# A change to a kernel

A Trainium2 kernel in raw Bass for eight cores. Each change is traced through the code before it is run; then its result is given, and at the end why.

## The inputs

From the reference program:

~~~python
kernel_name = 'mk_prb_d1_jaxref_1024_ba21f0'
def setup_inputs(seed: int = 0):
    np.random.seed(seed)
    _w = jnp.asarray
    def _L0_attn_setup():
        import jax, jax.numpy as jnp
        import numpy as np
        D_MODEL = 1024
        N_HEADS = 16
        HEAD_DIM = D_MODEL // N_HEADS
        ROPE_BASE = 10000.0
        def _rope_tables(T, dtype=jnp.float32):
            half = HEAD_DIM // 2
            inv_freq = 1.0 / ROPE_BASE ** (jnp.arange(0, HEAD_DIM, 2, dtype=jnp.float32) / HEAD_DIM)
            t = jnp.arange(T, dtype=jnp.float32)
            freqs = jnp.einsum('i,j->ij', t, inv_freq)
            return (jnp.cos(freqs).astype(dtype), jnp.sin(freqs).astype(dtype))
        def _apply_rotary(x, cos, sin):
            B, T, H, D = x.shape
            xr = x.reshape(B, T, H, D // 2, 2)
            x0, x1 = (xr[..., 0], xr[..., 1])
            c = cos[None, :, None, :]
            s = sin[None, :, None, :]
            out = jnp.stack([x0 * c - x1 * s, x0 * s + x1 * c], axis=-1)
            return out.reshape(B, T, H, D)
        key = jax.random.key(seed)
        ks = jax.random.split(key, 5)
        x = jax.random.normal(ks[0], (4, 1024, D_MODEL), dtype=jnp.float32)
        init = 1.0 / np.sqrt(D_MODEL)
        Wq = jax.random.uniform(ks[1], (D_MODEL, D_MODEL), jnp.float32, -init, init)
        Wk = jax.random.uniform(ks[2], (D_MODEL, D_MODEL), jnp.float32, -init, init)
        Wv = jax.random.uniform(ks[3], (D_MODEL, D_MODEL), jnp.float32, -init, init)
        Wo = jax.random.uniform(ks[4], (D_MODEL, D_MODEL), jnp.float32, -init, init)
        return {'x': x, 'Wq': Wq, 'Wk': Wk, 'Wv': Wv, 'Wo': Wo}
    _L0_attn_in = _L0_attn_setup()
    def _L0_ffn_setup():
        import jax, jax.numpy as jnp
        import numpy as np
        EMB_DIM = 1024
        HIDDEN = int(2 / 3 * 4 * EMB_DIM)
        NUM_EXPERTS = 8
        TOP_K = 2
        B, S = (4, 1024)
        key = jax.random.key(seed)
        ks = jax.random.split(key, 5)
        sc = 1.0 / np.sqrt(EMB_DIM)
        sh = 1.0 / np.sqrt(HIDDEN)
        return {'x': jax.random.normal(ks[0], (B, S, EMB_DIM), dtype=jnp.float32), 'Wg': jax.random.normal(ks[1], (NUM_EXPERTS, EMB_DIM), dtype=jnp.float32) * sc, 'W1': jax.random.normal(ks[2], (NUM_EXPERTS, HIDDEN, EMB_DIM), dtype=jnp.float32) * sc, 'W2': jax.random.normal(ks[3], (NUM_EXPERTS, HIDDEN, EMB_DIM), dtype=jnp.float32) * sc, 'W3': jax.random.normal(ks[4], (NUM_EXPERTS, EMB_DIM, HIDDEN), dtype=jnp.float32) * sh}
    _L0_ffn_in = _L0_ffn_setup()
    _d = {
        "L0_attn_x": _L0_attn_in["x"],
        "L0_attn_Wq": _L0_attn_in["Wq"],
        "L0_attn_Wk": _L0_attn_in["Wk"],
        "L0_attn_Wv": _L0_attn_in["Wv"],
        "L0_attn_Wo": _L0_attn_in["Wo"],
        "L0_ffn_Wg": _L0_ffn_in["Wg"],
        "L0_ffn_W1": _L0_ffn_in["W1"],
        "L0_ffn_W2": _L0_ffn_in["W2"],
        "L0_ffn_W3": _L0_ffn_in["W3"],
    }
    _x0 = _d["L0_attn_x"]
    _d["L0_attn_x"] = jax.random.normal(jax.random.fold_in(jax.random.key(seed), 1), (8, 2048, 1024), dtype=_x0.dtype)
    del _x0
    return _d
~~~

## The kernel

This version passes the check below. Parts that the changes do not touch are left out, as marked.

~~~python
import contextlib
import numpy as np
import concourse.bacc as bacc
import concourse.bass as bass
import concourse.mybir as mybir
from concourse.bass_utils import run_bass_kernel_spmd
F32 = mybir.dt.float32
BF16 = mybir.dt.bfloat16
I32 = mybir.dt.int32
AF = mybir.ActivationFunctionType
ALU = mybir.AluOpType
AX = mybir.AxisListType
T = 2048
D = 1024
KC = 8
NB = 16
NT = 4
NHP = 8
E = 8
HCH = 22
EPS = 1e-5
SCALE = 0.125
NBLK = 39
SLOTS = NBLK * 128
NPAIR = 20
NGRP = 5
HG = ((0, 6), (6, 12), (12, 17), (17, 22))
NQUAD = 10
AO = 0
QHS = 16384
KHS = 18432
VH = (20480, 22528)
PRB = (24576, 33792)
ATT = 26624
WQB, WQSB, WKB, WKSB = 28672, 29696, 30720, 31744
WVB = 32768
POOLB_N = 35840
RT1, RT2 = 0, 512
DIAG = 2048
A_XN = 0
A_PB = 32768
A_ARF = 104448
A_CSB = 113920
A_XG = 122112
A_XNF = 122112
A_XNR = 130304
A_RT = 163072
A_TMP = 201984
A_KEEP = 210176
A_END = 212800
A_XW = 65536
A_RES = 73728
A_SIL = 65536
A_HID = 67584
A_HST = 201984
A_W3 = (72960, 0)
A_HQ = 49152
A_RS0 = 67584
A_CMB = 72960
def n_groups(q):
    return (q + 4) // 4
def n_chunks(q):
    return ((q + 1) * 128 + 511) // 512
def quad_blocks(q):
    return range(q * 4, min(q * 4 + 4, NBLK))
GROUPS_HP = sum(2 * n_groups(q) for q in range(NB))
CHUNKS_HP = sum(2 * n_chunks(q) for q in range(NB))
UNITS_HP = 2 * NB
NPAIRS = HCH * NPAIR
NUNIT = 8 * NBLK
def build_nc():
    nc = bacc.Bacc("TRN2", target_bir_lowering=False)
    dt = nc.dram_tensor
    x_in = dt("x", [T, D], F32, kind="ExternalInput").ap()
    wq_l = dt("wq_l", [NHP, 128, 1024], F32, kind="ExternalInput").ap()
    wqs_l = dt("wqs_l", [NHP, 128, 1024], F32, kind="ExternalInput").ap()
    wk_l = dt("wk_l", [NHP, 128, 1024], F32, kind="ExternalInput").ap()
    wks_l = dt("wks_l", [NHP, 128, 1024], F32, kind="ExternalInput").ap()
    wv_r = dt("wv_r", [NHP, 128, 1024], F32, kind="ExternalInput").ap()
    wo_r = dt("wo_r", [NHP, 128, 1024], F32, kind="ExternalInput").ap()
    wg_r = dt("wg_r", [128, 64], F32, kind="ExternalInput").ap()
    w12_l = dt("w12_l", [HCH, KC, 128, 2048], F32, kind="ExternalInput").ap()
    w3_l = dt("w3_l", [2, HCH, 128, 4096], F32, kind="ExternalInput").ap()
    ct_in = dt("ct", [128, T], F32, kind="ExternalInput").ap()
    st_in = dt("st", [128, T], F32, kind="ExternalInput").ap()
    i128_in = dt("i128", [128, 128], F32, kind="ExternalInput").ap()
    trineg_in = dt("trineg", [128, 128], F32, kind="ExternalInput").ap()
    rc_in = dt("rc", [128, 560], F32, kind="ExternalInput").ap()
    out = dt("out", [T, D], F32, kind="ExternalOutput").ap()
    xg = dt("xg", [SLOTS, D], BF16).ap()
    hid_d = dt("hid_d", [HCH, 128, SLOTS], BF16).ap()
    y_d = [dt(f"y_d{h}", [SLOTS, 512], F32).ap() for h in range(2)]
    res_d = dt("res_d", [T, D], F32).ap()
    w3_b = dt("w3_b", [2, HCH, 128, 4096], BF16).ap()
    with contextlib.ExitStack() as ctx:
        en = ctx.enter_context
        base = (nc.sbuf_base + 31) // 32 * 32
        en(nc.sbuf_tensor("arena", [128, A_END], mybir.dt.uint8))
        def at(name, shape, dtype, off):
            return nc.alloc_sbuf_tensor_at(name, shape, dtype, offset=base + off)
        xn = at("xn", [128, KC * T], BF16, A_XN)
# ... lines 102 to 112 left out
        zt = at("zt", [128, D], BF16, A_XNR + 32768 + 12 * 544 + 2240 + 768 + 512)
        xgT = at("xgT", [128, KC * SLOTS], BF16, A_XG)
        i128f = at("i128f", [128, 128], F32, A_TMP)
        trineg = at("trineg_s", [128, 128], F32, A_TMP + 512)
        dgb = at("dgb", [128, 256], BF16, A_TMP + 1024)
        stat = at("stat", [128, 64], F32, A_TMP + 1536)
        wgr = at("wgr", [128, 64], F32, A_TMP + 1792)
        i128b = at("i128b", [128, 128], BF16, A_KEEP)
        gts = at("gts", [128, 64], F32, A_KEEP + 256)
        slots = at("slots", [128, 32], I32, A_KEEP + 512)
        tab = at("tab", [128, 64], I32, A_KEEP + 640)
        wo_off = [A_PB + WQB * 2 + i * 2048 for i in range(5)] + [A_CSB + i * 2048 for i in range(3)]
        wo = [at(f"wo{i}", [128, D], BF16, wo_off[i]) for i in range(NHP)]
        xw = [at(f"xw{i}", [128, D], F32, A_XW + i * 4096) for i in range(2)]
        rs = [at(f"rs{i}", [128, D], F32, A_RES + i * 4096) for i in range(2)]
        w12 = [[at(f"w12_{s}_{k}", [128, 2048], BF16, (s * KC + k) * 4096) for k in range(KC)]
               for s in range(2)]
        sil = [at(f"sil{i}", [128, 256], F32, A_SIL + i * 1024) for i in range(2)]
        hid = [at(f"hid{i}", [128, 256], BF16, A_HID + i * 512) for i in range(4)]
        hst = [at(f"hst{i}", [128, 1024], BF16, A_HST + i * 2048) for i in range(2)]
        w3 = [[at(f"w3_{s}_{c}", [128, 4096], BF16, A_W3[s] + c * 8192) for c in range(6)]
              for s in range(2)]
        hq = [at(f"hq{i}", [128, 6 * 512], BF16, A_HQ + i * 6144) for i in range(3)]
        yac = at("yac", [128, NBLK * 512], F32, A_XG)
        ya = [at(f"ya{i}", [128, 512], F32, A_TMP + i * 2048) for i in range(2)]
        yb = [at(f"yb{i}", [128, 512], F32, A_TMP + 4096 + i * 2048) for i in range(2)]
# ... lines 139 to 142 left out
        pp = en(nc.psum_tensor("pp", [128, 4096], F32))
        def sem(n):
            return en(nc.semaphore(n))
# ... lines 146 to 153 left out
        d_w12 = (sem("d_w120"), sem("d_w121"))
        d_hst = (sem("d_hst0"), sem("d_hst1"))
# ... lines 156 to 167 left out
        v_var, v_rstd, v_xn, v_xnf = sem("v_var"), sem("v_rstd"), sem("v_xn"), sem("v_xnf")
        v_mask, v_dm, v_rt = sem("v_mask"), sem("v_dm"), sem("v_rt")
        a_sd, a_xnr, a_xn, a_e2 = sem("a_sd"), sem("a_xnr"), sem("a_xn"), sem("a_e2")
        p_xt, p_gate, p_rank = sem("p_xt"), sem("p_gate"), sem("p_rank")
        p_qk, p_v, p_sc, p_tr, p_pv, p_wo = (sem("p_qk"), sem("p_v"), sem("p_sc"),
                                             sem("p_tr"), sem("p_pv"), sem("p_wo"))
        v_rope, v_diag, v_dgb, v_cast, v_wo = (sem("v_rope"), sem("v_diag"), sem("v_dgb"),
                                               sem("v_cast"), sem("v_wo"))
        a_v, a_exp, a_ao = sem("a_v"), sem("a_exp"), sem("a_ao")
        p_h, p_tp, a_sil, a_ev, v_hid = sem("p_h"), sem("p_tp"), sem("a_sil"), sem("a_ev"), sem("v_hid")
        p_y, v_y, v_cmb = sem("p_y"), sem("v_y"), sem("v_cmb")
        block = en(nc.Block())
        xn_kt = xn[:].rearrange("p (k t) -> p k t", k=KC)
        xgT_ks = xgT[:].rearrange("p (k t) -> p k t", k=KC)
        yac_jn = yac[:].rearrange("p (j n) -> p j n", j=NBLK)
        gate_ps = pp[:, 3584:3712]
        rank_ps = pp[:, 3840:3976]
        @block.sync
        def _(e):
# ... lines 187 to 199 left out
            e.wait_ge(p_gate, NB)
            e.wait_ge(v_rt, 2)
            for r in range(8):
                e.dma_start_transpose(xgT_ks[:, :, r * 624:(r + 1) * 624],
# ... lines 204 to 211 left out
                    e.dma_start(xw[b % 2][:],
                                x_in[(b + 2) * 128:(b + 3) * 128, :]).then_inc(d_xw[b % 2], 16)
            for c in range(HCH):
                for gi in range(NGRP):
                    g = c * NGRP + gi
                    w = min(1024, SLOTS - gi * 1024)
                    e.wait_ge(a_ev, g + 1)
                    e.dma_start(hid_d[c, :, gi * 1024:gi * 1024 + w],
                                hst[g % 2][:, 0:w]).then_inc(d_hst[g % 2], 16)
                if c == 2:
                    e.wait_ge(d_res[0], 16 * NB // 2)
                    e.wait_ge(d_res[1], 16 * NB // 2)
                    e.wait_ge(d_cv[0], 16 * HG[0][1])
                    for cc in range(HG[0][1]):
                        e.dma_start(w3[0][cc][:], w3_b[0, cc]).then_inc(d_w3[0], 16)
            e.wait_ge(p_h, NPAIRS)
            e.wait_ge(d_hst[0], 16 * HCH * NGRP // 2)
            e.wait_ge(d_hst[1], 16 * HCH * NGRP // 2)
            e.wait_ge(d_xgT, 16 * 8)
            n_quad = 0
            for h in range(2):
                for c0, c1 in HG:
                    for q in range(NQUAD):
                        w = len(quad_blocks(q)) * 128
                        ring = n_quad % 3
                        if n_quad >= 3:
                            po = n_quad - 3
                            e.wait_ge(p_y, (po // NQUAD) * NBLK + min((po % NQUAD) * 4 + 4, NBLK))
                        hv = hq[ring][:].rearrange("p (c t) -> p c t", c=6)
                        e.dma_start(hv[:, 0:c1 - c0, 0:w],
# ... lines 242 to 249 left out
        def _(e):
            e.memset(zt[:], 0.0).then_inc(g_zero, 1)
            e.dma_start(csb[:, 0:T], ct_in).then_inc(c_ct, 16)
            e.dma_start(csb[:, T:2 * T], st_in).then_inc(c_st, 16)
            e.dma_start(i128b[:], i128_in).then_inc(c_i128b, 16)
            for hp in range(NHP):
                if hp == 0:
# ... lines 257 to 268 left out
                if hp == 0:
                    e.wait_ge(v_rt, 1)
                    e.wait_ge(d_zero, 16 * NBLK)
                    for b in range(NB):
                        for k in range(2):
                            e.indirect_dma_start(
                                xg[:, :], bass.IndirectOffsetOnAxis(ap=slots[:, k * NB + b:k * NB + b + 1], axis=0),
                                xnr[:, b * D:(b + 1) * D], None).then_inc(d_scat, 16)
                for m in range(hp * 6, min(hp * 6 + 6, 2 * HCH)):
                    h, c = m // HCH, m % HCH
                    gh = sum(c >= c1 for _, c1 in HG)
                    e.dma_start(w3_b[h, c], w3_l[h, c]).then_inc(d_cv[h * 4 + gh], 16)
            e.wait_ge(p_v, 4 * NHP)
            e.wait_ge(p_qk, 16 * NHP)
            for i in range(5):
                e.dma_start(wo[i][:], wo_r[i]).then_inc(d_wo, 16)
            for k in range(KC):
                e.dma_start(w12[0][k][:], w12_l[0, k]).then_inc(d_w12[0], 16)
            e.wait_ge(v_rope, NHP * NT)
            for i in range(5, NHP):
                e.dma_start(wo[i][:], wo_r[i]).then_inc(d_wo, 16)
            e.wait_ge(p_wo, 2 * NB)
            for c in range(1, HCH):
                if c >= 2:
                    e.wait_ge(p_h, NPAIR * (c - 1))
                for k in range(KC):
                    e.dma_start(w12[c % 2][k][:], w12_l[c, k]).then_inc(d_w12[c % 2], 16)
            e.wait_ge(d_y, 16 * NQUAD)
            e.wait_ge(a_ev, HCH * NGRP)
            for i in range(2):
                e.wait_ge(d_hst[i], 16 * HCH * NGRP // 2)
            for tb in range(NB):
                if tb >= 2:
                    e.wait_ge(d_out[tb % 2], 16 * (tb // 2))
                e.indirect_dma_start(ya[tb % 2][:], None, y_d[0][:, :], bass.IndirectOffsetOnAxis(
                    ap=slots[:, tb:tb + 1], axis=0)).then_inc(d_g[tb % 2], 16)
                e.indirect_dma_start(yb[tb % 2][:], None, y_d[0][:, :], bass.IndirectOffsetOnAxis(
                    ap=slots[:, NB + tb:NB + tb + 1], axis=0)).then_inc(d_g[tb % 2], 16)
            e.wait_ge(p_y, 7 * NBLK)
            e.wait_ge(d_y, 16 * 2 * NQUAD)
            for tb in range(NB):
                if tb >= 8:
                    e.wait_ge(d_out2[tb % 8], 16)
                e.indirect_dma_start(ya2[tb % 8][:], None, y_d[1][:, :], bass.IndirectOffsetOnAxis(
                    ap=slots[:, tb:tb + 1], axis=0)).then_inc(d_g2[tb % 8], 16)
                e.indirect_dma_start(yb2[tb % 8][:], None, y_d[1][:, :], bass.IndirectOffsetOnAxis(
                    ap=slots[:, NB + tb:NB + tb + 1], axis=0)).then_inc(d_g2[tb % 8], 16)
        @block.tensor
        def _(e):
            e.wait_ge(c_i128f, 16)
            e.wait_ge(c_wgr, 16)
            def gate(b):
                e.wait_ge(v_xnf, b + 1)
                for kc in range(KC):
                    r = e.matmul(pp[:, 3584 + b * 8:3592 + b * 8],
                                 xnf[b % 2][:, kc * 128:(kc + 1) * 128],
                                 wgr[:, kc * 8:(kc + 1) * 8], start=kc == 0, stop=kc == KC - 1)
                r.then_inc(p_gate, 1)
# ... lines 327 to 343 left out
                             rcs[:, 432:560],
                             rt[0][:, b * 8:(b + 1) * 8].unsqueeze(1).to_broadcast([128, NB - b, 8]),
                             start=False, stop=b == NB - 1)
            r.then_inc(p_rank, 1)
            e.wait_ge(a_xn, NB)
            e.wait_ge(v_xnf, NB)
            reg_e = [e.alloc_register(f"blk{i}") for i in range(NBLK)]
            n_chunk, n_group = 0, 0
            bank_group = {4: 0, 5: 0}
            def second_half(hp, q, a, unit, n_group):
                e.wait_ge(v_dgb, unit + 1)
                for g in range(n_groups(q)):
                    bank = 4 + g % 2
                    if bank_group[bank]:
                        e.wait_ge(v_cast, bank_group[bank])
                    for j in range(min(4, q + 1 - g * 4)):
                        kb = g * 4 + j
                        r = e.matmul(pp[:, bank * 512 + j * 128:bank * 512 + (j + 1) * 128],
                                     pb[:, PRB[a] + kb * 128:PRB[a] + (kb + 1) * 128],
                                     dgb[:, a * 128:(a + 1) * 128], start=True, stop=True)
                    r.then_inc(p_tr, 1)
                    n_group += 1
                    bank_group[bank] = n_group
                e.wait_ge(v_cast, n_group)
                if a == 0 and hp * NB + q > 0:
                    e.wait_ge(a_ao, hp * NB + q)
                reg = 3072 + (q % 2) * 128
                vb = VH[hp % 2]
                for kb in range(q + 1):
                    r = e.matmul(pp[64 * a:64 * a + 64, reg:reg + 128],
                                 pb[:, vb + kb * 128 + 64 * a:vb + kb * 128 + 64 * a + 64],
                                 pb[:, ATT + kb * 128:ATT + (kb + 1) * 128],
                                 start=kb == 0, stop=kb == q,
                                 tile_position=(0, 64) if a else None)
                r.then_inc(p_pv, 1)
                return n_group
            for hp in range(NHP):
# ... lines 381 to 412 left out
                for qb in range(NB):
                    for a in range(2):
# ... lines 415 to 420 left out
                        for c in range(n_chunks(qb)):
                            w = min(512, (qb + 1) * 128 - c * 512)
                            e.matmul(pp[:, sb0 + c * 512:sb0 + c * 512 + w],
                                     pb[64 * a:64 * a + 64, QHS + qb * 128:QHS + (qb + 1) * 128],
# ... lines 425 to 427 left out
                            n_group = second_half(hp, (qb * 2 + a - 1) // 2, (a + 1) % 2,
                                                  unit - 1, n_group)
                n_group = second_half(hp, NB - 1, 1, (hp + 1) * UNITS_HP - 1, n_group)
                if hp == 0:
                    e.wait_ge(v_rt, 2)
                    for i in range(NBLK):
                        e.reg_load(reg_e[i], tab[0:1, i:i + 1])
            e.wait_ge(a_ao, NHP * NB)
            e.wait_ge(d_wo, 16 * NHP)
            for b in range(NB):
                for n in range(2):
                    k = b * 2 + n
                    bank = 6 + k % 2
# ... lines 441 to 445 left out
                                     wo[hp][:, n * 512:(n + 1) * 512],
                                     start=hp == 0, stop=hp == NHP - 1)
                    r.then_inc(p_wo, 1)
            e.wait_ge(d_xgT, 16 * 8)
            e.wait_ge(a_exp, NHP * UNITS_HP)
            e.wait_ge(v_cast, n_group)
            def transposes(n):
                c, pi = n // NPAIR, n % NPAIR
                g = n // 4
                if pi % 4 == 0 and g >= 2:
                    e.wait_ge(a_ev, g - 1)
                e.wait_ge(v_hid, n + 1)
                tp = pp[:, (4 + g % 2) * 512:(5 + g % 2) * 512].bitcast(BF16)
                for j in range(min(2, NBLK - pi * 2)):
                    o = (pi % 4) * 256 + j * 128
                    r = e.transpose(tp[:, o:o + 128], hid[n % 4][:, j * 128:(j + 1) * 128], i128b[:])
                r.then_inc(p_tp, 1)
            for n in range(NPAIRS):
                c, pi = n // NPAIR, n % NPAIR
                if pi == 0:
                    e.wait_ge(d_w12[c % 2], 16 * KC * (c // 2 + 1))
                if n >= 4:
                    e.wait_ge(v_hid, n - 3)
                for j in range(min(2, NBLK - pi * 2)):
                    i = pi * 2 + j
                    v = e.snap(reg_e[i], min_val=0, max_val=1792)
                    for k in range(KC):
                        e.compute_val(v * 2 + (base + ((c % 2) * KC + k) * 4096))
                    po = (n % 4) * 512 + j * 256
                    for k in range(KC):
                        r = e.matmul(pp[:, po:po + 256],
                                     xgT[:, k * SLOTS + i * 128:k * SLOTS + (i + 1) * 128],
                                     w12[c % 2][k][:, bass.ds(v, 256)],
                                     start=k == 0, stop=k == KC - 1)
                r.then_inc(p_h, 1)
                if n >= 2:
                    transposes(n - 2)
            transposes(NPAIRS - 2)
            transposes(NPAIRS - 1)
            e.wait_ge(a_ev, HCH * NGRP)
            e.wait_ge(v_hid, NPAIRS)
            for h in range(2):
                for gh, (c0, c1) in enumerate(HG):
                    s = h * 4 + gh
                    n_prev = sum(HG[t % 4][1] - HG[t % 4][0] for t in range(s % 2, s + 1, 2))
                    e.wait_ge(d_w3[s % 2], 16 * n_prev)
                    for q in range(NQUAD):
                        n_quad = s * NQUAD + q
                        e.wait_ge(d_hq[n_quad % 3], 16 * (n_quad // 3 + 1))
                        for i in quad_blocks(q):
                            u = s * NBLK + i
                            if u >= 6:
                                e.wait_ge(v_y, u - 5)
                            v = e.snap(e.snap(reg_e[i], min_val=0, max_val=1792) * 2)
                            for c in range(c1 - c0):
                                e.compute_val(v * 2 + (base + A_W3[s % 2] + c * 8192))
                            bank = u % 6
                            for c in range(c1 - c0):
                                ho = c * 512 + (i % 4) * 128
                                r = e.matmul(pp[:, bank * 512:(bank + 1) * 512],
                                             hq[n_quad % 3][:, ho:ho + 128],
                                             w3[s % 2][c][:, bass.ds(v, 512)],
                                             start=c == 0, stop=c == c1 - c0 - 1)
                            r.then_inc(p_y, 1)
        @block.scalar
        def _(e):
            def rows(b):
                e.wait_ge(v_xn, b + 1)
                e.copy(xnr[:, b * D:(b + 1) * D], xt[b][:]).then_inc(a_xnr, 1)
            def cols(b):
                e.wait_ge(v_xnf, b + 1)
                e.copy(xn_kt[:, :, b * 128:(b + 1) * 128],
                       xnf[b % 2][:].rearrange("p (k t) -> p k t", k=KC)).then_inc(a_xn, 1)
            for g in range(4):
                e.wait_ge(v_var, g + 1)
# ... lines 521 to 532 left out
            for hp in range(NHP):
                for g4 in range(4):
# ... lines 535 to 538 left out
                    vo = VH[hp % 2] + g4 * 512
                    e.copy(pb[:, vo:vo + 512], pp[:, bank * 512:(bank + 1) * 512]).then_inc(a_v, 1)
                for qb in range(NB):
                    for a in range(2):
# ... lines 543 to 552 left out
                        e.activation(pb[:, PRB[a] + qb * 128:PRB[a] + (qb + 1) * 128],
                                     arf[:, DIAG + a * 128:DIAG + (a + 1) * 128], AF.Exp,
                                     bias=stat[:, s + 1:s + 2], scale=SCALE,
                                     accum_out=stat[:, s + 3:s + 4]).then_inc(a_exp, 1)
                        if a == 0 and qb > 0:
                            q = qb - 1
                            reg = 3072 + (q % 2) * 128
                            e.wait_ge(p_pv, unit)
                            e.copy(pb[:, AO + hp * T + q * 128:AO + hp * T + (q + 1) * 128],
                                   pp[:, reg:reg + 128]).then_inc(a_ao, 1)
                q = NB - 1
                reg = 3072 + (q % 2) * 128
                e.wait_ge(p_pv, (hp + 1) * UNITS_HP)
                e.copy(pb[:, AO + hp * T + q * 128:AO + hp * T + (q + 1) * 128],
                       pp[:, reg:reg + 128]).then_inc(a_ao, 1)
            def evict(g):
                w = min(1024, SLOTS - (g % NGRP) * 1024)
                e.wait_ge(p_tp, g * 4 + 4)
                if g >= 2:
                    e.wait_ge(d_hst[g % 2], 16 * (g // 2))
                tp = pp[:, (4 + g % 2) * 512:(5 + g % 2) * 512].bitcast(BF16)
                e.copy(hst[g % 2][:, 0:w], tp[:, 0:w]).then_inc(a_ev, 1)
            e.wait_ge(v_wo, 2 * NB)
            for n in range(NPAIRS):
                w = min(2, NBLK - (n % NPAIR) * 2)
                e.wait_ge(p_h, n + 1)
                if n >= 2:
                    e.wait_ge(v_hid, n - 1)
                hv = pp[:, (n % 4) * 512:(n % 4) * 512 + 512].rearrange("p (j s) -> p j s", j=2)
                e.activation(sil[n % 2][:].rearrange("p (j s) -> p j s", j=2)[:, 0:w, :],
                             hv[:, 0:w, 0:128], AF.Silu).then_inc(a_sil, 1)
                if n % 4 == 1 and n >= 5:
                    evict(n // 4 - 1)
            evict(HCH * NGRP - 1)
            def store_y(h, q):
                blks = quad_blocks(q)
                e.wait_ge(v_y, (h * 4 + 3) * NBLK + blks[-1] + 1)
                e.dma_start(y_d[h][blks[0] * 128:(blks[-1] + 1) * 128, :]
                            .rearrange("(j p) n -> p j n", p=128),
                            yac_jn[:, blks[0]:blks[-1] + 1, :]).then_inc(d_y, 16)
            def load_w3(i):
                h, (c0, c1) = i // 4, HG[i % 4]
                e.wait_ge(d_cv[i], 16 * (c1 - c0))
                for cc in range(c0, c1):
                    e.dma_start(w3[i % 2][cc - c0][:], w3_b[h, cc]).then_inc(d_w3[i % 2], 16)
            e.wait_ge(p_h, NPAIRS)
            e.wait_ge(a_ev, HCH * NGRP)
            for i in range(2):
                e.wait_ge(d_hst[i], 16 * HCH * NGRP // 2)
            load_w3(1)
            for i in range(2, 5):
                e.wait_ge(p_y, (i - 1) * NBLK)
                load_w3(i)
            for q in range(NQUAD):
                store_y(0, q)
            e.wait_ge(p_y, 4 * NBLK)
            load_w3(5)
            for tb in range(NB):
                if tb == 8:
                    e.wait_ge(p_y, 5 * NBLK)
                    load_w3(6)
                if tb >= 2:
# ... lines 615 to 618 left out
            for tb in (14, 15):
                e.wait_ge(v_cmb, tb + 1)
                e.dma_start(out[tb * 128:(tb + 1) * 128, 0:512], ya[tb % 2][:]).then_inc(d_out[tb % 2], 16)
            e.wait_ge(p_y, 6 * NBLK)
            load_w3(7)
            e.wait_ge(p_y, 7 * NBLK)
            for tb in range(8):
                e.dma_start(rb2[tb][:], res_d[tb * 128:(tb + 1) * 128, 512:1024]).then_inc(d_rb2[tb], 16)
# ... lines 627 to 635 left out
        def _(e):
            n_step = 0
            def step(r):
                nonlocal n_step
                n_step += 1
                r.then_inc(v_step, 1)
                e.wait_ge(v_step, n_step)
            mv = lnst[:, 0:32].rearrange("p (b s) -> p b s", s=2)
            def stats(g):
                e.wait_ge(d_x[g], 16 * 4)
                for b in range(g * 4, g * 4 + 4):
                    e.bn_stats(bns[:, b * 12:b * 12 + 6], xt[b][:, 0:512])
                    r = e.bn_stats(bns[:, b * 12 + 6:b * 12 + 12], xt[b][:, 512:1024])
                step(r)
                for b in range(g * 4, g * 4 + 4):
                    r = e.bn_aggr(lnst[:, b * 2:b * 2 + 2], bns[:, b * 12:b * 12 + 12])
                step(r)
                e.tensor_scalar(lnst[:, 48 + g * 4:52 + g * 4], mv[:, g * 4:g * 4 + 4, 1], EPS, None,
                                ALU.add).then_inc(v_var, 1)
            def norm(g):
                e.wait_ge(a_sd, g + 1)
                step(e.reciprocal(lnst[:, 64 + g * 4:68 + g * 4], lnst[:, 32 + g * 4:36 + g * 4]))
                step(e.scalar_tensor_tensor(lnst[:, 80 + g * 4:84 + g * 4], mv[:, g * 4:g * 4 + 4, 0],
                                            -1.0, lnst[:, 64 + g * 4:68 + g * 4], ALU.mult, ALU.mult))
                for b in range(g * 4, g * 4 + 4):
                    e.tensor_scalar(xt[b][:], xt[b][:], lnst[:, 64 + b:65 + b], lnst[:, 80 + b:81 + b],
                                    ALU.mult, ALU.add).then_inc(v_xn, 1)
            def gather_cols(b):
                e.wait_ge(p_xt, b + 1)
                if b >= 2:
                    e.wait_ge(p_gate, b - 1)
                    e.wait_ge(a_xn, b - 1)
                o = (b % 2) * 1024
                e.tensor_copy(xnf[b % 2][:], pp[:, o:o + 1024]).then_inc(v_xnf, 1)
            stats(0)
            for g in range(4):
# ... lines 672 to 674 left out
                for b in range(g * 4, g * 4 + 4):
                    gather_cols(b)
            def be(i):
                return rt[i][:, 0:128].rearrange("p (b e) -> p b e", e=8)
            def cb(a):
                return a.unsqueeze(2).to_broadcast([128, NB, 8])
            lg, oh1, oh2, ta, tb_ = be(1), be(2), be(3), be(4), be(5)
# ... lines 682 to 709 left out
            step(e.memset(st8[:, 32:40], 0.0))
            step(e.tensor_tensor_scan(st8[:, 8:16], st8[:, 24:32], st8[:, 0:8], 0.0, ALU.mult, ALU.add))
            step(e.tensor_tensor(st8[:, 16:24], st8[:, 8:16], st8[:, 0:8], ALU.subtract))
            step(e.scalar_tensor_tensor(be(4), st8[:, 16:24].unsqueeze(1).to_broadcast([128, NB, 8]),
                                        128.0, be(7), ALU.mult, ALU.add))
            e.tensor_tensor(be(5), oh1, be(4), ALU.mult)
            step(e.tensor_tensor(be(10), oh2, be(4), ALU.mult))
            e.reduce_sum(rt[6][:, 48:64], be(5), axis=AX.X)
            step(e.reduce_sum(rt[6][:, 64:80], be(10), axis=AX.X))
            e.tensor_copy(slots[:], rt[6][:, 48:80]).then_inc(v_rt, 1)
            gt = rt[11][0:1, 0:40]
            step(e.memset(gt, 0.0))
            for ex in range(1, E):
                step(e.scalar_tensor_tensor(gt[:, 0:NBLK], rcs[0:1, 256:256 + NBLK], st8[0:1, 16 + ex:17 + ex],
                                            gt[:, 0:NBLK], ALU.is_ge, ALU.add))
            e.tensor_scalar(tab[0:1, 0:NBLK], gt[:, 0:NBLK], 256.0, None, ALU.mult).then_inc(v_rt, 1)
            e.wait_ge(a_e2, 1)
            step(e.tensor_scalar(gts[:, 48:64], gts[:, 32:48], 1.0, None, ALU.add))
            step(e.reciprocal(gts[:, 0:16], gts[:, 48:64]))
            step(e.tensor_tensor(gts[:, 16:32], gts[:, 32:48], gts[:, 0:16], ALU.mult))
            e.wait_ge(v_rt, 2)
            e.wait_ge(c_ct, 16)
            e.wait_ge(c_st, 16)
# ... lines 733 to 737 left out
            r1, r2 = arf[:, RT1:RT1 + 512], arf[:, RT2:RT2 + 512]
            def cast_groups(hp, q, unit, n_group):
                if unit > 0:
                    e.wait_ge(p_pv, unit)
                for g in range(n_groups(q)):
                    bank = 4 + g % 2
                    w = min(4, q + 1 - g * 4) * 128
                    e.wait_ge(p_tr, n_group + 1)
                    e.tensor_copy(pb[:, ATT + g * 512:ATT + g * 512 + w],
                                  pp[:, bank * 512:bank * 512 + w]).then_inc(v_cast, 1)
                    n_group += 1
                return n_group
            for hp in range(NHP):
# ... lines 751 to 768 left out
                for qb in range(NB):
                    for a in range(2):
# ... lines 771 to 800 left out
                        e.tensor_scalar(dgb[:, a * 128:(a + 1) * 128], i128b[:],
                                        stat[:, s + 5:s + 6], None, ALU.mult).then_inc(v_dgb, 1)
                n_group = cast_groups(hp, NB - 1, (hp + 1) * UNITS_HP - 1, n_group)
            for b in range(NB):
# ... lines 805 to 811 left out
                    e.tensor_tensor(rs[b % 2][:, n * 512:(n + 1) * 512],
                                    xw[b % 2][:, n * 512:(n + 1) * 512],
                                    pp[:, bank * 512:(bank + 1) * 512], ALU.add).then_inc(v_wo, 1)
            for n in range(NPAIRS):
                w = min(2, NBLK - (n % NPAIR) * 2)
                e.wait_ge(a_sil, n + 1)
                if n >= 4:
                    e.wait_ge(p_tp, n - 3)
                hv = pp[:, (n % 4) * 512:(n % 4) * 512 + 512].rearrange("p (j s) -> p j s", j=2)
                e.tensor_tensor(hid[n % 4][:].rearrange("p (j s) -> p j s", j=2)[:, 0:w, :],
                                sil[n % 2][:].rearrange("p (j s) -> p j s", j=2)[:, 0:w, :],
                                hv[:, 0:w, 128:256], ALU.mult).then_inc(v_hid, 1)
            def combine(tb):
                p = tb % 2
                e.wait_ge(d_rb[p], 16 * (tb // 2 + 1))
                e.wait_ge(d_g[p], 32 * (tb // 2 + 1))
                step(e.scalar_tensor_tensor(ya[p][:], ya[p][:], gts[:, tb:tb + 1], rb[p][:],
                                            ALU.mult, ALU.add))
                e.scalar_tensor_tensor(ya[p][:], yb[p][:], gts[:, 16 + tb:17 + tb], ya[p][:],
                                       ALU.mult, ALU.add).then_inc(v_cmb, 1)
            n_cmb = 0
            for s in range(8):
                for i in range(NBLK):
                    u = s * NBLK + i
                    bank = u % 6
                    yj = yac[:, i * 512:(i + 1) * 512]
# ... lines 838 to 842 left out
                    else:
                        e.wait_ge(v_y, u - NBLK + 1)
                        e.tensor_tensor(yj, yj, pp[:, bank * 512:(bank + 1) * 512],
                                        ALU.add).then_inc(v_y, 1)
# ... lines 847 to 849 left out
            for tb in range(NB):
# ... lines 851 to 855 left out
                e.scalar_tensor_tensor(ya2[p][:], yb2[p][:], gts[:, 16 + tb:17 + tb], ya2[p][:],
                                       ALU.mult, ALU.add).then_inc(v_cmb, 1)
    return nc
def _lhsT_tiles(w):
    return np.ascontiguousarray(
        w.reshape(8, 128, 8, 128).transpose(0, 3, 2, 1).reshape(8, 128, 1024))
def _swap_rows(w):
    return np.ascontiguousarray(w.reshape(-1, 2, w.shape[-1])[:, ::-1, :].reshape(w.shape))
def kernel(L0_attn_x, L0_attn_Wq, L0_attn_Wk, L0_attn_Wv, L0_attn_Wo,
# ... lines 865 to 878 left out
    wv_r = _lhsT_tiles(Wv)
    wo_r = np.ascontiguousarray(Wo.T.reshape(8, 128, 1024))
    wg_r = np.ascontiguousarray(Wg.reshape(8, 8, 128).transpose(2, 1, 0).reshape(128, 64))
    HPAD = HCH * 128
    W1p = np.zeros((E, HPAD, D), np.float32)
    W1p[:, :2730] = W1
    W2p = np.zeros((E, HPAD, D), np.float32)
    W2p[:, :2730] = W2
    W3p = np.zeros((E, D, HPAD), np.float32)
    W3p[:, :, :2730] = W3
    w12 = np.stack([W1p, W2p], 0).reshape(2, E, HCH, 128, 8, 128)
    w12_l = np.ascontiguousarray(w12.transpose(2, 4, 5, 1, 0, 3)).reshape(HCH, 8, 128, 2048)
    w3_l = np.ascontiguousarray(
        W3p.reshape(E, 2, 512, HCH, 128).transpose(1, 3, 4, 0, 2)).reshape(2, HCH, 128, 4096)
    inv_freq = 1.0 / (10000.0 ** (np.arange(0, 64, 2, dtype=np.float64) / 64.0))
    tt = np.arange(T, dtype=np.float64)
    fr = np.outer(tt, inv_freq)
    cosv = np.cos(fr)
# ... lines 897 to 900 left out
    sgn = np.where(p % 2 == 0, -1.0, 1.0)
    st = (sinv[:, fi].T * sgn[:, None]).astype(np.float32)
    i128 = np.eye(128, dtype=np.float32)
    qi = np.arange(128)[:, None]
# ... lines 905 to 907 left out
    rc[:, 0:128] = np.tile(8.0 - np.arange(8), 16)[None, :]
    rc[:, 128:256] = np.tile(128.0 * np.arange(16), 8)[None, :]
# ... lines 910 to 923 left out
~~~

## The check

Each version is built for the chip and then run in the instruction-level simulator with its race detector on. The run must end, and the outputs must be finite and agree with the reference within bounds. A version can fail by a data race, a semaphore race, a deadlock, NaN or inf, wrong values, a read of memory that it has not written, or a refusal by the build. The simulator fills memory that was never written with NaN and refuses most reads of bytes that still belong to an earlier tile. The race detector takes semaphore waits and drains, with what follows from them, as order. Queue order serves between TensorE's matmuls and transposes, except in the row-tile case below; on another engine it does not order a compute instruction's write after an earlier compute instruction's read, whatever the distance. It also counts as data races, when nothing orders them, two engines on one PSUM bank and 32-partition quadrant, reads included; two matmuls from different row tiles of one tiling mode into one bank and quadrant; and two Pool instructions in which different Q7 cores both read or both write the same 16 partitions, the cores being counted from each operand's start partition. A wait on an engine's compute instruction covers its earlier compute instructions. Most reads of SBUF or PSUM bytes last written under another tensor's name are refused, padding included.

## Change 1, to the kernel above

~~~diff
--- before.py
+++ after.py
@@ -125,10 +125,11 @@
         wo = [at(f"wo{i}", [128, D], BF16, wo_off[i]) for i in range(NHP)]
         xw = [at(f"xw{i}", [128, D], F32, A_XW + i * 4096) for i in range(2)]
         rs = [at(f"rs{i}", [128, D], F32, A_RES + i * 4096) for i in range(2)]
-        w12 = [[at(f"w12_{s}_{k}", [128, 2048], BF16, (s * KC + k) * 4096) for k in range(KC)]
+        w12 = [[at(f"w12_{s}_{i}", [128, 1024], BF16, (s * 2 * KC + i) * 2048) for i in range(2 * KC)]
                for s in range(2)]
+        w12m = [[at(f"w12m_{s}_{i}", [128, 2048], BF16, (s * KC + i) * 4096) for i in range(KC)]
+                for s in range(2)]
         sil = [at(f"sil{i}", [128, 256], F32, A_SIL + i * 1024) for i in range(2)]
-        hid = [at(f"hid{i}", [128, 256], BF16, A_HID + i * 512) for i in range(4)]
         hst = [at(f"hst{i}", [128, 1024], BF16, A_HST + i * 2048) for i in range(2)]
         w3 = [[at(f"w3_{s}_{c}", [128, 4096], BF16, A_W3[s] + c * 8192) for c in range(6)]
               for s in range(2)]
@@ -174,7 +175,7 @@
         v_rope, v_diag, v_dgb, v_cast, v_wo = (sem("v_rope"), sem("v_diag"), sem("v_dgb"),
                                                sem("v_cast"), sem("v_wo"))
         a_v, a_exp, a_ao = sem("a_v"), sem("a_exp"), sem("a_ao")
-        p_h, p_tp, a_sil, a_ev, v_hid = sem("p_h"), sem("p_tp"), sem("a_sil"), sem("a_ev"), sem("v_hid")
+        p_h, a_sil, v_hid = sem("p_h"), sem("a_sil"), sem("v_hid")
         p_y, v_y, v_cmb = sem("p_y"), sem("v_y"), sem("v_cmb")
         block = en(nc.Block())
         xn_kt = xn[:].rearrange("p (k t) -> p k t", k=KC)
@@ -215,7 +216,7 @@
                 for gi in range(NGRP):
                     g = c * NGRP + gi
                     w = min(1024, SLOTS - gi * 1024)
-                    e.wait_ge(a_ev, g + 1)
+                    e.wait_ge(v_hid, 4 * (g + 1))
                     e.dma_start(hid_d[c, :, gi * 1024:gi * 1024 + w],
                                 hst[g % 2][:, 0:w]).then_inc(d_hst[g % 2], 16)
                 if c == 2:
@@ -283,7 +284,7 @@
             for i in range(5):
                 e.dma_start(wo[i][:], wo_r[i]).then_inc(d_wo, 16)
             for k in range(KC):
-                e.dma_start(w12[0][k][:], w12_l[0, k]).then_inc(d_w12[0], 16)
+                e.dma_start(w12m[0][k][:], w12_l[0, k]).then_inc(d_w12[0], 16)
             e.wait_ge(v_rope, NHP * NT)
             for i in range(5, NHP):
                 e.dma_start(wo[i][:], wo_r[i]).then_inc(d_wo, 16)
@@ -292,9 +293,9 @@
                 if c >= 2:
                     e.wait_ge(p_h, NPAIR * (c - 1))
                 for k in range(KC):
-                    e.dma_start(w12[c % 2][k][:], w12_l[c, k]).then_inc(d_w12[c % 2], 16)
+                    e.dma_start(w12m[c % 2][k][:], w12_l[c, k]).then_inc(d_w12[c % 2], 16)
             e.wait_ge(d_y, 16 * NQUAD)
-            e.wait_ge(a_ev, HCH * NGRP)
+            e.wait_ge(v_hid, NPAIRS)
             for i in range(2):
                 e.wait_ge(d_hst[i], 16 * HCH * NGRP // 2)
             for tb in range(NB):
@@ -347,7 +348,7 @@
             r.then_inc(p_rank, 1)
             e.wait_ge(a_xn, NB)
             e.wait_ge(v_xnf, NB)
-            reg_e = [e.alloc_register(f"blk{i}") for i in range(NBLK)]
+            reg_h = [e.alloc_register(f"blk{i}") for i in range(NBLK)]
             n_chunk, n_group = 0, 0
             bank_group = {4: 0, 5: 0}
             def second_half(hp, q, a, unit, n_group):
@@ -431,7 +432,7 @@
                 if hp == 0:
                     e.wait_ge(v_rt, 2)
                     for i in range(NBLK):
-                        e.reg_load(reg_e[i], tab[0:1, i:i + 1])
+                        e.reg_load(reg_h[i], tab[0:1, i:i + 1])
             e.wait_ge(a_ao, NHP * NB)
             e.wait_ge(d_wo, 16 * NHP)
             for b in range(NB):
@@ -449,17 +450,6 @@
             e.wait_ge(d_xgT, 16 * 8)
             e.wait_ge(a_exp, NHP * UNITS_HP)
             e.wait_ge(v_cast, n_group)
-            def transposes(n):
-                c, pi = n // NPAIR, n % NPAIR
-                g = n // 4
-                if pi % 4 == 0 and g >= 2:
-                    e.wait_ge(a_ev, g - 1)
-                e.wait_ge(v_hid, n + 1)
-                tp = pp[:, (4 + g % 2) * 512:(5 + g % 2) * 512].bitcast(BF16)
-                for j in range(min(2, NBLK - pi * 2)):
-                    o = (pi % 4) * 256 + j * 128
-                    r = e.transpose(tp[:, o:o + 128], hid[n % 4][:, j * 128:(j + 1) * 128], i128b[:])
-                r.then_inc(p_tp, 1)
             for n in range(NPAIRS):
                 c, pi = n // NPAIR, n % NPAIR
                 if pi == 0:
@@ -468,21 +458,18 @@
                     e.wait_ge(v_hid, n - 3)
                 for j in range(min(2, NBLK - pi * 2)):
                     i = pi * 2 + j
-                    v = e.snap(reg_e[i], min_val=0, max_val=1792)
-                    for k in range(KC):
-                        e.compute_val(v * 2 + (base + ((c % 2) * KC + k) * 4096))
-                    po = (n % 4) * 512 + j * 256
-                    for k in range(KC):
-                        r = e.matmul(pp[:, po:po + 256],
-                                     xgT[:, k * SLOTS + i * 128:k * SLOTS + (i + 1) * 128],
-                                     w12[c % 2][k][:, bass.ds(v, 256)],
-                                     start=k == 0, stop=k == KC - 1)
+                    v = e.snap(reg_h[i], min_val=0, max_val=896)
+                    for m in range(2):
+                        for k in range(KC):
+                            e.compute_val(v * 2 + (base + ((c % 2) * 2 * KC + m * KC + k) * 2048))
+                    for m in range(2):
+                        po = (n % 4) * 512 + j * 256 + m * 128
+                        for k in range(KC):
+                            r = e.matmul(pp[:, po:po + 128], w12[c % 2][m * KC + k][:, bass.ds(v, 128)],
+                                         xgT[:, k * SLOTS + i * 128:k * SLOTS + (i + 1) * 128],
+                                         start=k == 0, stop=k == KC - 1)
                 r.then_inc(p_h, 1)
-                if n >= 2:
-                    transposes(n - 2)
-            transposes(NPAIRS - 2)
-            transposes(NPAIRS - 1)
-            e.wait_ge(a_ev, HCH * NGRP)
+            e.wait_ge(v_hid, NPAIRS)
             e.wait_ge(v_hid, NPAIRS)
             for h in range(2):
                 for gh, (c0, c1) in enumerate(HG):
@@ -496,7 +483,7 @@
                             u = s * NBLK + i
                             if u >= 6:
                                 e.wait_ge(v_y, u - 5)
-                            v = e.snap(e.snap(reg_e[i], min_val=0, max_val=1792) * 2)
+                            v = e.snap(e.snap(reg_h[i], min_val=0, max_val=896) * 4)
                             for c in range(c1 - c0):
                                 e.compute_val(v * 2 + (base + A_W3[s % 2] + c * 8192))
                             bank = u % 6
@@ -565,13 +552,6 @@
                 e.wait_ge(p_pv, (hp + 1) * UNITS_HP)
                 e.copy(pb[:, AO + hp * T + q * 128:AO + hp * T + (q + 1) * 128],
                        pp[:, reg:reg + 128]).then_inc(a_ao, 1)
-            def evict(g):
-                w = min(1024, SLOTS - (g % NGRP) * 1024)
-                e.wait_ge(p_tp, g * 4 + 4)
-                if g >= 2:
-                    e.wait_ge(d_hst[g % 2], 16 * (g // 2))
-                tp = pp[:, (4 + g % 2) * 512:(5 + g % 2) * 512].bitcast(BF16)
-                e.copy(hst[g % 2][:, 0:w], tp[:, 0:w]).then_inc(a_ev, 1)
             e.wait_ge(v_wo, 2 * NB)
             for n in range(NPAIRS):
                 w = min(2, NBLK - (n % NPAIR) * 2)
@@ -581,9 +561,6 @@
                 hv = pp[:, (n % 4) * 512:(n % 4) * 512 + 512].rearrange("p (j s) -> p j s", j=2)
                 e.activation(sil[n % 2][:].rearrange("p (j s) -> p j s", j=2)[:, 0:w, :],
                              hv[:, 0:w, 0:128], AF.Silu).then_inc(a_sil, 1)
-                if n % 4 == 1 and n >= 5:
-                    evict(n // 4 - 1)
-            evict(HCH * NGRP - 1)
             def store_y(h, q):
                 blks = quad_blocks(q)
                 e.wait_ge(v_y, (h * 4 + 3) * NBLK + blks[-1] + 1)
@@ -596,7 +573,7 @@
                 for cc in range(c0, c1):
                     e.dma_start(w3[i % 2][cc - c0][:], w3_b[h, cc]).then_inc(d_w3[i % 2], 16)
             e.wait_ge(p_h, NPAIRS)
-            e.wait_ge(a_ev, HCH * NGRP)
+            e.wait_ge(v_hid, NPAIRS)
             for i in range(2):
                 e.wait_ge(d_hst[i], 16 * HCH * NGRP // 2)
             load_w3(1)
@@ -722,7 +699,7 @@
             for ex in range(1, E):
                 step(e.scalar_tensor_tensor(gt[:, 0:NBLK], rcs[0:1, 256:256 + NBLK], st8[0:1, 16 + ex:17 + ex],
                                             gt[:, 0:NBLK], ALU.is_ge, ALU.add))
-            e.tensor_scalar(tab[0:1, 0:NBLK], gt[:, 0:NBLK], 256.0, None, ALU.mult).then_inc(v_rt, 1)
+            e.tensor_scalar(tab[0:1, 0:NBLK], gt[:, 0:NBLK], 128.0, None, ALU.mult).then_inc(v_rt, 1)
             e.wait_ge(a_e2, 1)
             step(e.tensor_scalar(gts[:, 48:64], gts[:, 32:48], 1.0, None, ALU.add))
             step(e.reciprocal(gts[:, 0:16], gts[:, 48:64]))
@@ -815,10 +792,12 @@
             for n in range(NPAIRS):
                 w = min(2, NBLK - (n % NPAIR) * 2)
                 e.wait_ge(a_sil, n + 1)
-                if n >= 4:
-                    e.wait_ge(p_tp, n - 3)
+                g = n // 4
+                if n % 4 == 0 and g >= 2:
+                    e.wait_ge(d_hst[g % 2], 16 * (g // 2))
                 hv = pp[:, (n % 4) * 512:(n % 4) * 512 + 512].rearrange("p (j s) -> p j s", j=2)
-                e.tensor_tensor(hid[n % 4][:].rearrange("p (j s) -> p j s", j=2)[:, 0:w, :],
+                ho = (n % 4) * 256
+                e.tensor_tensor(hst[g % 2][:, ho:ho + 256].rearrange("p (j s) -> p j s", j=2)[:, 0:w, :],
                                 sil[n % 2][:].rearrange("p (j s) -> p j s", j=2)[:, 0:w, :],
                                 hv[:, 0:w, 128:256], ALU.mult).then_inc(v_hid, 1)
             def combine(tb):
@@ -887,7 +866,8 @@
     W3p = np.zeros((E, D, HPAD), np.float32)
     W3p[:, :, :2730] = W3
     w12 = np.stack([W1p, W2p], 0).reshape(2, E, HCH, 128, 8, 128)
-    w12_l = np.ascontiguousarray(w12.transpose(2, 4, 5, 1, 0, 3)).reshape(HCH, 8, 128, 2048)
+    w12_l = np.ascontiguousarray(w12.transpose(2, 0, 4, 5, 1, 3).reshape(HCH, 8, 2, 128, 1024)
+                                 .transpose(0, 1, 3, 2, 4)).reshape(HCH, 8, 128, 2048)
     w3_l = np.ascontiguousarray(
         W3p.reshape(E, 2, 512, HCH, 128).transpose(1, 3, 4, 0, 2)).reshape(2, HCH, 128, 4096)
     inv_freq = 1.0 / (10000.0 ** (np.arange(0, 64, 2, dtype=np.float64) / 64.0))
~~~

### Trace

1. The diff, hunk by hunk.
- Tensors: `w12` becomes 16 tensors of [128,1024] per slot. `w12m`, 8 of [128,2048] per slot, is new over the same bytes. `hid` goes.
- Semaphores: `p_tp` and `a_ev` go.
- Sync: the `hid_d` store waits on `v_hid` at 4*(g+1).
- Pool: both weight loads now write `w12m`. The wait before the `ya`/`yb` gathers becomes `v_hid`.
- TensorE: registers are renamed `reg_h`. `transposes` is removed. Weights become stationary, `xgT` moving, in two 128-column groups per block. The W3 offset becomes register times 4.
- ScalarE: `evict` is removed; `load_w3` waits on `v_hid`.
- VectorE: the table factor is 128. The product goes to `hst` with a `d_hst` wait.
- Host: `w12_l` is reordered.

2. Host layout against SBUF layout. `w12` has axes (m, E, HCH, h, k, p). `transpose(2, 0, 4, 5, 1, 3)` gives (HCH, m, k, p, E, h). Merging m and k gives index m*8+k from 0 to 15, split as 8 by 2, and the second transpose puts the pair beside p. So `w12_l[c, kk]` holds, per partition, index 2kk in columns 0..1023 and 2kk+1 in columns 1024..2047. `w12m[s][kk]` starts at (s*8+kk)*4096, and `w12[s][i]` at (s*16+i)*2048. For s=0, kk=3: 12288, against i=6 at 12288 and i=7 at 14336. For s=1, kk=7: 61440, against i=14 at 61440 and i=15 at 63488. The bytes agree, and slot 1 ends at 65536, as before. Is the expert offset right? Each index holds 8 experts of 128 columns, and the table gives 128*e, at most 896, the declared maximum. `ds(v, 128)` ends at 1024. The placement question closes on these numbers.

3. Who writes the weight bytes, and under which name? Both load sites were renamed: `e.dma_start(w12m[0][k][:], w12_l[0, k])` for chunk 0 and `e.dma_start(w12m[c % 2][k][:], w12_l[c, k])` for the rest. The matmul's operand is `w12[c % 2][m * KC + k][:, bass.ds(v, 128)]`, a tensor named `w12_0_0` at c=0, m=0, k=0. That tensor is a separate `at(...)` allocation over the bytes, not a slice or rearrangement of `w12m_0_0`. No printed line writes anything through `w12`. At n=0, `e.wait_ge(d_w12[c % 2], 16 * KC * (c // 2 + 1))` waits for 128, which the eight loads deliver, so ordering is sound. The bytes at offset 0 were nevertheless last written under `w12m_0_0`, and the read carries `w12_0_0`. The check refuses most reads of bytes last written under another tensor's name. This happens at the first FFN matmul (i=0, k=0), for any expert v and every schedule. The earlier form used one name for both load and read, so it did not meet this. Finding: a refused read.

4. Is there an earlier new fault? Everything up to that matmul is nearly unchanged: the register rename is consistent at allocation, `reg_load`, and both `snap` sites. `tab` is written with factor 128 before `v_rt` reaches 2, which TensorE waits for. The attention and output projection hunks carry no changed line. Nothing here precedes step 3.

5. Matmul operands. The stationary operand is [128,128] with a register-held column offset, the moving operand [128,128], and the output [128,128] fp32. With contraction over p in both, the output has hidden units on partitions and slots on columns. The Trainium skill's TensorE page gives `lhsT.T @ rhs`, which matches. Does the build accept a register offset on the stationary side? The Trainium skill does not say, and no printed line bars it.

6. PSUM accumulation. Block j, group m writes columns (n%4)*512 + j*256 + m*128, up to four groups in one bank. Each group finishes its eight matmuls before the next `start`. The Trainium skill's PSUM page says `first_mm` clears bits over the bank and not data, so a finished group's sums stay. Columns 0:128 of each block are W1 (m=0), read by Silu; 128:256 are W2, read by the product. This closes.

7. PSUM reuse between engines. Pair n writes bank n%4 after `v_hid` >= n-3, meaning pair n-4's product has completed. At n=4 that is `v_hid` >= 1. The product waits for `a_sil` n+1, so Silu's read of that bank is over. Silu n waits `v_hid` n-1 before reusing `sil[n%2]`, so n=2 needs pair 0 consumed. No two engines meet on one bank. The removed transposes took banks 4 and 5 out of the loop.

8. `hst` replacing `hid`. g = n//4 runs 0..109; ho takes 0, 256, 512, 768. At n=8, g=2, the wait is `d_hst[0]` >= 16, the store of g=0. At n=436, g=109, it is `d_hst[1]` >= 864, which is 54 stores of the odd ring, the last being g=107. The sync engine stores g after `v_hid` 4*(g+1), which covers all four products. The last pair of a chunk has w=1 and fills 768..895; the store's width there is 4992-4096 = 896. No unwritten column is stored.

9. Are `hst`'s old occupants finished at n=0? It starts at `A_TMP`, over `i128f`, `trineg`, `dgb`, `stat` and `wgr`. The first product waits `a_sil` 1, and Silu waits `p_h` 1. Those cover earlier ScalarE exp operands and TensorE reads of `dgb`. The VectorE output is SBUF, with one PSUM input and one SBUF input, within the PSUM page's limit.

10. Waits that left with the removed blocks. `transposes` held the `a_ev` and `v_hid` waits, `evict` the `p_tp` and `d_hst` waits; `p_tp` also guarded `hid`. The `d_hst` guard moved to VectorE. The later `a_ev` waits became `v_hid` at NPAIRS=440, which is reachable. The loop has no cycle: the store of g waits only for products 4g..4g+3, and product 4(g+2) waits only for that store. W3 offsets are 128*e*4 = 512*e, at most 3584, right for 4096 columns.

11. Weighing. Layout, counts and ordering all hold on the printed lines. The weight read through `w12` of bytes written through `w12m` is met by the first expert matmul and does not depend on timing. The forecast is that the simulator refuses that read as data belonging to another tensor, before any FFN output is formed.

Verdict before the run: it reads memory that it has not written, or goes out of bounds (chance of passing: 6 in 100).

### Result

The version read memory that it had not written, or went out of bounds.

~~~text
RuntimeError: Attempt to read data for sbuf tensor w12_0_0_110 (id: 68) accessed memory that's potentially conflicting with
  - w12m_0_0_142 (line 100, 
~~~

## Trying a fix

Step 3 found this fault: the cut message pairs `w12_0_0` (read) with `w12m_0_0` (writer) over arena offset 0. One name must serve both sides; loading through `w12` at both sites also leaves the matmul's register addresses untouched, while the semaphore count doubles.

~~~diff
--- before.py
+++ after.py
@@ -128,6 +128,4 @@
         w12 = [[at(f"w12_{s}_{i}", [128, 1024], BF16, (s * 2 * KC + i) * 2048) for i in range(2 * KC)]
                for s in range(2)]
-        w12m = [[at(f"w12m_{s}_{i}", [128, 2048], BF16, (s * KC + i) * 4096) for i in range(KC)]
-                for s in range(2)]
         sil = [at(f"sil{i}", [128, 256], F32, A_SIL + i * 1024) for i in range(2)]
         hst = [at(f"hst{i}", [128, 1024], BF16, A_HST + i * 2048) for i in range(2)]
@@ -284,6 +282,6 @@
             for i in range(5):
                 e.dma_start(wo[i][:], wo_r[i]).then_inc(d_wo, 16)
-            for k in range(KC):
-                e.dma_start(w12m[0][k][:], w12_l[0, k]).then_inc(d_w12[0], 16)
+            for i in range(2 * KC):
+                e.dma_start(w12[0][i][:], w12_l[0, i // 2, :, (i % 2) * 1024:(i % 2 + 1) * 1024]).then_inc(d_w12[0], 16)
             e.wait_ge(v_rope, NHP * NT)
             for i in range(5, NHP):
@@ -293,6 +291,7 @@
                 if c >= 2:
                     e.wait_ge(p_h, NPAIR * (c - 1))
-                for k in range(KC):
-                    e.dma_start(w12m[c % 2][k][:], w12_l[c, k]).then_inc(d_w12[c % 2], 16)
+                for i in range(2 * KC):
+                    e.dma_start(w12[c % 2][i][:],
+                                w12_l[c, i // 2, :, (i % 2) * 1024:(i % 2 + 1) * 1024]).then_inc(d_w12[c % 2], 16)
             e.wait_ge(d_y, 16 * NQUAD)
             e.wait_ge(v_hid, NPAIRS)
@@ -454,5 +453,5 @@
                 c, pi = n // NPAIR, n % NPAIR
                 if pi == 0:
-                    e.wait_ge(d_w12[c % 2], 16 * KC * (c // 2 + 1))
+                    e.wait_ge(d_w12[c % 2], 32 * KC * (c // 2 + 1))
                 if n >= 4:
                     e.wait_ge(v_hid, n - 3)
~~~

Sixteen loads fill indices 0 to 15 under the names that the matmuls read, from the matching halves of `w12_l`. Each chunk adds 256 to its semaphore, and the wait asks for 256*(c//2+1), at most 2816. The risk is a hidden fault past the first expert matmul, in the `hst` handover or the operand order; steps 5 to 10 give no sign of one, so a pass is likely. Chance of passing: 87 in 100.

The patched version passed the check.

The run confirms that the refused read is gone and that no further fault shows in the simulator; it was not run on a chip. Each byte gets the same value as before, and no check was loosened, so the patch satisfies the name rule and mends no wrong value. It gives up the eight merged loads per chunk for sixteen of half the width. Both load sites are mended, and no other printed line names `w12m`. No hunk was tested alone.

## Why change 1 failed

The deciding rule is the check's: most reads of SBUF or PSUM bytes last written under another tensor's name are refused, however the addresses and waits agree. Before the change each `w12` tensor was both the target of the load and the operand of the matmul, so one name covered its bytes.

By the code's offsets, index i = 2kk or 2kk+1 lands at the same address in both forms of the load, and the full count of 128 means that the data has landed, by the Trainium skill's DMA page. A chip has no tensor names in these addresses, so only the checker objects; not run on a chip.

The trace in hindsight. The forecast was right, and step 3 decided it.

One step is too strong. Step 10 says that a store "waits only" for its four products and that product 4(g+2) "waits only for that store"; the product also waits for `a_sil`, and the stores after c == 2 stand behind the sync queue's `d_res` and `d_cv[0]` waits. Its conclusion of no cycle holds, since the patched version has the same waits there and ran to the end. Recounted: kk=3 of slot 0 at 12288 against i=6 at 12288 and i=7 at 14336; slot 1 ending at 65536; g=109 waiting for 16*54 = 864; last store width 4992-4096 = 896; largest W3 offset 7*512 = 3584.

The failing version was built with a register offset on the stationary side, which settles step 5's doubt. The patched version's pass, with the same matmul, PSUM and `hst` lines, bears out the conclusions of steps 5 to 10 in the simulator. Step 4 spoke of attention and projection parts partly left out, resting on the diff not changing them.

To carry over. When separately allocated tensors lie over the same SBUF or PSUM bytes, for instance so that a load and a matmul can use different shapes, check that each read uses the name under which the bytes were last written, since this check refuses most reads under another name even where addresses and waits agree.
